# Vector engine's side work in the expert-tile loop: later placement of the last group's routing and the third tile table

A Trainium2 kernel in raw Bass, reviewed for correctness before it was run.

## The reference

~~~python
import numpy as np
import jax
import jax.numpy as jnp
def _softmax(x, axis=-1):
    return jax.nn.softmax(x, axis=axis)
def _gelu(x):
    return jax.nn.gelu(x, approximate=True)
def _silu(x):
    return jax.nn.silu(x)
def _sigmoid(x):
    return jax.nn.sigmoid(x)
def _layernorm(x, axis=-1, eps=1e-05):
    m = jnp.mean(x, axis=axis, keepdims=True)
    v = jnp.var(x, axis=axis, keepdims=True)
    return (x - m) / jnp.sqrt(v + eps)
def _scatter_add(tgt, idx, src, axis=0):
    return tgt.at[idx].add(src)
def _segment_sum(src, seg, n):
    return jax.ops.segment_sum(src, seg, n)
kernel_name = 'mk_seq_postln_d1_jaxref_r8_343fdb'
def setup_inputs(seed: int=0):
    np.random.seed(seed)
    _w = jnp.asarray
    def _L0_attn_setup():
        import jax, jax.numpy as jnp
        import numpy as np
        NUM_HEADS = 16
        HIDDEN = 128
        HEAD_DIM = HIDDEN // NUM_HEADS
        B, L = (2, 256)
        key = jax.random.key(seed)
        ks = jax.random.split(key, 5)
        scale = 1.0 / np.sqrt(HIDDEN)
        return {'x': jax.random.normal(ks[0], (B, L, HIDDEN), dtype=jnp.float32), 'Wq': jax.random.normal(ks[1], (HIDDEN, HIDDEN), dtype=jnp.float32) * scale, 'Wk': jax.random.normal(ks[2], (HIDDEN, HIDDEN), dtype=jnp.float32) * scale, 'Wv': jax.random.normal(ks[3], (HIDDEN, HIDDEN), dtype=jnp.float32) * scale, 'Wo': jax.random.normal(ks[4], (HIDDEN, HIDDEN), dtype=jnp.float32) * scale}
    _L0_attn_in = _L0_attn_setup()
    def _L0_ffn_setup():
        import jax, jax.numpy as jnp
        import numpy as np
        B, L, D = (2, 128, 128)
        HID, E, K = (256, 8, 2)
        key = jax.random.key(seed)
        ks = jax.random.split(key, 4)
        std = 0.02
        return {'x': jax.random.normal(ks[0], (B, L, D), dtype=jnp.float32), 'router_scale': jnp.ones((D,), dtype=jnp.float32), 'router_w': jax.random.normal(ks[1], (D, E), dtype=jnp.float32) * std, 'gating_w': jax.random.normal(ks[2], (E, 2, HID, D), dtype=jnp.float32) * std, 'linear_w': jax.random.normal(ks[3], (E, HID, D), dtype=jnp.float32) * std, 'per_expert_scale': jnp.ones((E,), dtype=jnp.float32)}
    _L0_ffn_in = _L0_ffn_setup()
    _d = {'L0_attn_x': _L0_attn_in['x'], 'L0_attn_Wq': _L0_attn_in['Wq'], 'L0_attn_Wk': _L0_attn_in['Wk'], 'L0_attn_Wv': _L0_attn_in['Wv'], 'L0_attn_Wo': _L0_attn_in['Wo'], 'L0_ffn_router_scale': _L0_ffn_in['router_scale'], 'L0_ffn_router_w': _L0_ffn_in['router_w'], 'L0_ffn_gating_w': _L0_ffn_in['gating_w'], 'L0_ffn_linear_w': _L0_ffn_in['linear_w'], 'L0_ffn_per_expert_scale': _L0_ffn_in['per_expert_scale']}
    _x0 = _d['L0_attn_x']
    _d['L0_attn_x'] = jax.random.normal(jax.random.fold_in(jax.random.key(seed), 1), (1, 2048, 128), dtype=_x0.dtype)
    del _x0
    return _d
def reference(L0_attn_x, L0_attn_Wq, L0_attn_Wk, L0_attn_Wv, L0_attn_Wo, L0_ffn_router_scale, L0_ffn_router_w, L0_ffn_gating_w, L0_ffn_linear_w, L0_ffn_per_expert_scale):
    def _L0_attn_ref(x, Wq, Wk, Wv, Wo):
        import jax, jax.numpy as jnp
        import numpy as np
        NUM_HEADS = 16
        HIDDEN = 128
        HEAD_DIM = HIDDEN // NUM_HEADS
        B, L = (2, 256)
        b, l, _ = x.shape
        q = (x @ Wq.T).reshape(b, l, NUM_HEADS, HEAD_DIM)
        k = (x @ Wk.T).reshape(b, l, NUM_HEADS, HEAD_DIM)
        v = (x @ Wv.T).reshape(b, l, NUM_HEADS, HEAD_DIM)
        q = jax.nn.elu(q) + 1.0
        k = jax.nn.elu(k) + 1.0
        kv = jnp.einsum('blhd,blhe->blhde', k, v)
        kv_cumsum = jnp.cumsum(kv, axis=1)
        k_cumsum = jnp.cumsum(k, axis=1)
        out = jnp.einsum('blhd,blhde->blhe', q, kv_cumsum)
        normalizer = jnp.clip(jnp.einsum('blhd,blhd->blh', q, k_cumsum), 1e-06, None)
        out = out / normalizer[..., None]
        out = out.reshape(b, l, HIDDEN)
        return out @ Wo.T
    def _L0_ffn_ref(x, router_scale, router_w, gating_w, linear_w, per_expert_scale):
        import jax, jax.numpy as jnp
        import numpy as np
        B, L, D = (2, 128, 128)
        HID, E, K = (256, 8, 2)
        d = x.shape[-1]
        var = jnp.mean(jnp.square(x), axis=-1, keepdims=True)
        r_in = x * jax.lax.rsqrt(var + 1e-06)
        r_in = r_in * jax.lax.rsqrt(jnp.array(d, dtype=r_in.dtype)) * router_scale
        logits = jnp.dot(r_in, router_w).astype(jnp.float32)
        probs = jax.nn.softmax(logits, axis=-1)
        _, top_k_idx = jax.lax.top_k(logits, K)
        indicator = jax.nn.one_hot(top_k_idx, probs.shape[-1], dtype=probs.dtype)
        gate_weights = indicator.sum(axis=-2) * probs
        renorm = jnp.sum(gate_weights, axis=-1, keepdims=True)
        renorm = jnp.where(renorm > 0.0, renorm, 1.0)
        weights = probs / renorm
        top_k_w = jnp.take_along_axis(weights, top_k_idx, axis=-1)
        combine = jnp.einsum('blke,blk->ble', indicator, top_k_w)
        combine = combine * per_expert_scale
        gate0 = jnp.einsum('bld,ehd->bleh', x, gating_w[:, 0])
        gate1 = jnp.einsum('bld,ehd->bleh', x, gating_w[:, 1])
        act = jax.nn.gelu(gate0) * gate1
        out = jnp.einsum('bleh,ehd,ble->bld', act, linear_w, combine)
        return out.astype(x.dtype)
    x = L0_attn_x
    x = _layernorm(x + _L0_attn_ref(x, L0_attn_Wq, L0_attn_Wk, L0_attn_Wv, L0_attn_Wo), axis=-1)
    x = _layernorm(x + _L0_ffn_ref(x, L0_ffn_router_scale, L0_ffn_router_w, L0_ffn_gating_w, L0_ffn_linear_w, L0_ffn_per_expert_scale), axis=-1)
    return x
_drawn_inputs = setup_inputs
def setup_inputs(seed=0):
    import zlib
    import numpy as np
    out = dict(_drawn_inputs(seed))
    spreads = {'L0_ffn_router_scale': (1.0, 0.6), 'L0_ffn_per_expert_scale': (1.0, 0.6)}
    factors = {'L0_attn_Wq': 3.459,
     'L0_ffn_router_w': 8.0,
     'L0_ffn_gating_w': 8.0,
     'L0_ffn_linear_w': 8.0}
    for name, (base, spread) in spreads.items():
        noise = np.random.default_rng([zlib.crc32(name.encode()), seed]).standard_normal(out[name].shape)
        drawn = base * np.exp(spread * noise) if base else spread * noise
        out[name] = jnp.asarray(drawn.astype(out[name].dtype))
    for name, factor in factors.items():
        out[name] = (out[name] * factor).astype(out[name].dtype)
    return out
~~~

## The kernel before

This version passed the check below.

Parts that the change does not touch are left out, as marked.

~~~python
from contextlib import ExitStack
import concourse.bass as bass
from concourse import mybir
from concourse.alu_op_type import AluOpType as ALU
F32 = mybir.dt.float32
F32R = mybir.dt.float32r
BF16 = mybir.dt.bfloat16
I32 = mybir.dt.int32
U32 = mybir.dt.uint32
ACT = mybir.ActivationFunctionType
AX = mybir.AxisListType
P = 128
D = 128
T = 2048
CHUNKS = T // P
GROUP = 4
GROUPS = CHUNKS // GROUP
PAIR = 2
PAIRS = CHUNKS // PAIR
PE_PAIRS = (3, 5, 6, 7)
POOL_PAIRS = (1, 2, 4)
V_PAIR = PAIRS - 1
H, HD = 16, 8
HE = HD + 1
KV = H * HE * HD
HEADS = [(0, 6), (6, 12), (12, 16)]
E, K, HID = 8, 2, 256
HB = HID // P
REGION = T + P
SPARE = E * REGION
BUFS = 16
FULL = T * K // P
TILES = FULL + E - 1
QUOTA = [0]
# ... lines 35 to 37 left out
PHASES = len(QUOTA) - 1
MOST = max(b - a for a, b in zip(QUOTA, QUOTA[1:]))
CUM0 = 4
POW_AT, ROWS_AT = 5, 7
NSPARE = TILES - FULL
PADS = E + NSPARE
ROW = D + 2
LN_EPS, RMS_EPS, DEN_MIN = 1e-5, 1e-6, 1e-6
BELOW = -3.0e38
CONST = {}
# ... lines 48 to 52 left out
NCONST = _at
# ... lines 54 to 66 left out
def build(nc, xT, x, wqkv, wo, rw, rscale, pes, gate_w, lin_w, consts, out):
    zbuf = nc.dram_tensor("zbuf", (SPARE + NSPARE * P, ROW), F32, kind="Internal").ap()
    both = nc.dram_tensor("both", (K * T + PADS * P, D), F32, kind="Internal").ap()
    with ExitStack() as ctx:
        def sb(name, shape, dt=F32):
            return ctx.enter_context(nc.sbuf_tensor(name, shape, dt))
        def bank(name, shape):
            return ctx.enter_context(nc.psum_tensor(name, shape, F32))
        def sem(name):
            return ctx.enter_context(nc.semaphore(name))
        C = sb("C", [P, NCONST])
# ... lines 78 to 120 left out
        R = {n: sb("r_" + n, [P, GROUP, E]) for n in ("eq1", "key1", "rest", "eq2", "key2")}
# ... lines 122 to 163 left out
        B = [bank(f"bank{i}", [P, 512]) for i in range(8)]
# ... lines 165 to 767 left out
        def _(ve):
# ... lines 769 to 833 left out
                ve.reciprocal(rden[:, :], den[:, :]).then_inc(rden_done, 1)
                between(7)
                ve.wait_ge(rden_done, n + 1)
                after(ve, oTp_done, n - 1)
                ve.tensor_tensor(o[:, m % 2, :].rearrange("p (h d) -> p h d", d=HD), heads(inter_ps)[:, :, 0:HD],
                                 rden[:, :].unsqueeze(2).to_broadcast([P, H, HD]), ALU.mult).then_inc(o_done, 1)
                between(8)
            def by_token(t):
                return t.unsqueeze(2).to_broadcast([P, GROUP, E])
            def by_rank(t):
                return t.unsqueeze(1).to_broadcast([P, K, GROUP, E])
            def tt(out, a, b, op, last=0):
                st.ready(last)
                st.did(ve.tensor_tensor(out, a, b, op))
            def ts(out, a, s1, s2, op0, op1=None, last=0):
                st.ready(last)
                st.did(ve.tensor_scalar(out, a, s1, s2, op0) if op1 is None else
                       ve.tensor_scalar(out, a, s1, s2, op0, op1))
            def reduce(out, a, op, last=0):
                st.ready(last)
                st.did(ve.tensor_reduce(out, a, AX.X, op))
            def inverse(out, a, last=0):
                st.ready(last)
                st.did(ve.reciprocal(out, a))
            def copy(out, a, last=0):
                st.ready(last)
                st.did(ve.tensor_copy(out, a))
            desc = const("desc").rearrange("p (c e) -> p c e", e=E)
            A = {n: t[:, :, :] for n, t in R.items()} | {n: t[:, :] for n, t in R1.items()}
            def cols(g):
                return slice(GROUP * g, GROUP * g + GROUP)
            def mean(g, a, b):
                ve.wait_ge(y_used, GROUP * g + b)
                c = slice(GROUP * g + a, GROUP * g + b)
                ve.tensor_scalar(negm[:, c], ysum[:, c], -1.0 / D, None, ALU.mult).then_inc(negm_done, 1)
            def mean_and_variance(g, i):
                if i == 1:
                    mean(g, 0, GROUP)
                if i == 4:
                    ve.wait_ge(ssq_done, GROUP * g + GROUP)
                    ts(vare[:, g, 0], ssq[:, cols(g)], 1.0 / D, LN_EPS, ALU.mult, ALU.add)
                if i == 5:
                    inverse(vrec[:, :], vare[:, g, 0])
                if i == 6:
                    tt(vrel[:, :], ssq[:, cols(g)], vrec[:, :], ALU.mult)
                if i == 7:
                    st.ready()
                    ve.tensor_scalar(vare[:, g, 1], vrel[:, :], D * RMS_EPS, None, ALU.add)\
                      .then_inc(vare_done, 1)
            def shifts_of(g):
                ve.wait_ge(root_done, g + 1)
                ve.wait_ge(negm_done, g + 2 if is_last(g) else g + 1)
                ve.tensor_tensor(shift[:, cols(g)], negm[:, cols(g)], root[:, g, 0], ALU.mult)\
                  .then_inc(shift_done, 1)
            def choose(g, i):
                logit = lgs[:, :, :]
                if i == 3:
                    ve.wait_ge(lgs_done, g + 1)
                    reduce(A["m1"], logit, ALU.max)
                if i == 4:
                    tt(A["eq1"], logit, by_token(A["m1"]), ALU.is_equal)
                    tt(A["key1"], A["eq1"], desc, ALU.mult)
                if i == 5:
                    reduce(A["k1"], A["key1"], ALU.max)
                    tt(A["ind1"], desc, by_token(A["k1"]), ALU.is_equal)
                if i == 6:
                    st.ready()
                    st.did(ve.scalar_tensor_tensor(out=A["rest"], in0=A["ind1"], scalar=BELOW, in1=logit,
                                                   op0=ALU.mult, op1=ALU.add))
                    reduce(A["m2"], A["rest"], ALU.max)
                if i == 7:
                    tt(A["eq2"], A["rest"], by_token(A["m2"]), ALU.is_equal)
                    tt(A["key2"], A["eq2"], desc, ALU.mult)
                if i == 8:
                    reduce(A["k2"], A["key2"], ALU.max)
                    tt(A["ind2"], desc, by_token(A["k2"]), ALU.is_equal)
                    tt(A["gap"], A["m2"], A["m1"], ALU.subtract, last=1)
                    st.ready(1)
                    ve.tensor_tensor(ind[:, :].rearrange("p (c e) -> p c e", e=E), A["ind1"], A["ind2"],
                                     ALU.add).then_inc(ind_done, 1)
                    st.ready()
                    ve.tensor_tensor(A["dlog"], A["gap"], root[:, g, 1], ALU.mult).then_inc(dlog_done, 1)
            def weigh_and_place(g, i):
                if i == 2:
                    ve.wait_ge(rank_done, g + 1)
                    ve.wait_ge(ind_done, g + 1)
                    tt(pos12[:, :, :, :],
                       by_rank(rank_of(g)[:, 0:GROUP * E].rearrange("p (c e) -> p c e", e=E)), ind12[:, :, :, :],
                       ALU.mult, last=1)
                    st.ready()
                    ve.tensor_copy(base[:, :], rank_of(g)[:, GROUP * E:]).then_inc(rank_used, 1)
                if i == 3:
                    ve.wait_ge(elog_done, g + 1)
                    ts(A["esum"], A["elog"], 1.0, None, ALU.add)
                    tt(pe12[:, :, :, :], pes_b[:, :].unsqueeze(1).unsqueeze(1).to_broadcast([P, K, GROUP, E]),
                       ind12[:, :, :, :], ALU.mult, last=1)
                if i == 4:
                    inverse(w12[:, 0], A["esum"], last=1)
                    reduce(pe_of[:, :, :], pe12[:, :, :, :], ALU.add, last=1)
                if i == 5:
                    tt(w12[:, 1], w12[:, 0], A["elog"], ALU.mult, last=1)
                if i == 6:
                    tt(rows[:, cols(g), :, D].rearrange("p c r -> p r c"), w12[:, :, :], pe_of[:, :, :], ALU.mult)
                if i == 7:
                    st.ready()
                    ve.tensor_reduce(slot[:, g], pos12[:, :, :, :], AX.X, ALU.max).then_inc(route_done, 1)
            behind = range(GROUP // 2, GROUP)
            def normalise_behind():
                g = GROUPS - 1
                ve.wait_ge(shift_done, GROUPS)
                for i in behind:
                    c = GROUP * g + i
                    ve.tensor_scalar(rows[:, c, :, 0:D],
                                     y[:, c % (2 * GROUP), :].unsqueeze(1).to_broadcast([P, K, D]),
                                     root[:, g, 0, i:i + 1], shift[:, c:c + 1], ALU.mult, ALU.add)\
                      .then_inc(v_z_done, 1)
            def centre(g, i):
                if i == 3:
                    shifts_of(g)
            def table(p, i):
                n = QUOTA[p + 1] - QUOTA[p]
                a, b = CONST["tile"]
                num_t = C[0:1, a:a + n]
                a, b = CONST["row"]
                num_r = C[0:1, a:a + n]
                mine = slice(QUOTA[p], QUOTA[p + 1])
                top = cum[3][:, CUM0:]
                if i == 0:
                    st.ready()
                    st.did(ve.scalar_tensor_tensor(out=nt_i[:, :], in0=base[:, :],
                                                   scalar=float(P - 1 if p == PHASES - 1 else 0), in1=const("ebase"),
                                                   op0=ALU.add, op1=ALU.subtract))
                    tt(moved[:, :], done_rows[:, p, 1:], done_rows[:, p, 0:E], ALU.subtract, last=1)
                    ts(nt_s[:, :], nt_i[:, :], P.bit_length() - 1, None, ALU.arith_shift_right, last=1)
                if i == 1:
                    st.ready()
                    st.did(ve.scalar_tensor_tensor(out=cum[0][:, CUM0:], in0=done_rows[:, p, 0:E], scalar=-1.0 / P,
                                                   in1=nt_s[:, :], op0=ALU.mult, op1=ALU.add))
                    ts(skip0[:, :], cum[0][:, CUM0:], float(-P), float(REGION), ALU.mult, ALU.add)
                    tt(cum[1][:, CUM0:], cum[0][:, CUM0:], cum[0][:, CUM0 - 1:-1], ALU.add, last=1)
                if i == 2:
                    tt(skip[:, :], skip0[:, :], moved[:, :], ALU.add, last=1)
                    tt(cum[2][:, CUM0:], cum[1][:, CUM0:], cum[1][:, CUM0 - 2:-2], ALU.add, last=1)
                    tt(cum[3][:, CUM0:], cum[2][:, CUM0:], cum[2][:, CUM0 - 4:-4], ALU.add)
                if i == 3:
                    tt(past[:, 0:n, :], top[0:1, :].unsqueeze(1).to_broadcast([1, n, E]),
                       num_t.unsqueeze(2).to_broadcast([1, n, E]), ALU.is_le)
                    ts(mcum[:, :], cum[3][:, CUM0 - 1:], float(n), None, ALU.min, last=1)
                if i == 4:
                    tt(pskip[:, 0:n, :], past[:, 0:n, :], skip[0:1, :].unsqueeze(1).to_broadcast([1, n, E]),
                       ALU.mult, last=1)
                    tt(taken[:, :], mcum[:, 1:], mcum[:, 0:E], ALU.subtract, last=1)
                    reduce(te_f[:, 0:n], past[:, 0:n, :], ALU.add, last=2)
                if i == 5:
                    reduce(tr_f[:, 0:n], pskip[:, 0:n, :], ALU.add, last=2)
                    ts(tile_e[:, mine], te_f[:, 0:n], float(E - 1), None, ALU.min, last=1)
                    st.ready(2)
                    st.did(ve.scalar_tensor_tensor(out=done_rows[:, p + 1, 0:E], in0=taken[:, :], scalar=float(P),
                                                   in1=done_rows[:, p, 0:E], op0=ALU.mult, op1=ALU.add))
                    st.ready(1)
                    ve.scalar_tensor_tensor(out=tile_r[:, mine], in0=num_r, scalar=done_rows[0:1, p, 0:1],
                                            in1=tr_f[:, 0:n], op0=ALU.add, op1=ALU.add).then_inc(table_done, 1)
            parts = (mean_and_variance, centre, choose, weigh_and_place)
            def step(g, m, route):
                def between(i):
                    if route == 2 and i == 5 and is_last(g):
                        mean(g, 0, GROUP - 1)
                    if route is not None:
                        parts[route](g - 1, i)
                    if route == 1 and is_last(g) and i >= 3:
                        table(0, i - 3)
                if exists(g, m - 1):
                    attend(g, m - 1, between)
                else:
                    if exists(g, m + 2):
                        features(g, m + 2)
                    if isinstance(g, int) and g == 0 and m == 0:
                        mask_state(0, 0)
                    for i in range(9):
                        if route == 3 and i == 2:
                            mean(g, GROUP - 1, GROUP)
                        if route == 3 and i == 5:
                            mean_and_variance(g, 4)
                        if route == 3 and i == 6:
                            mean_and_variance(g, 5)
                            mean_and_variance(g, 6)
                            mean_and_variance(g, 7)
                        between(i)
            groups(ve, step)
            last = GROUPS - 1
            def beside(k):
                if k == 0:
                    shifts_of(last)
                    normalise_behind()
                if k in (1, 2, 3):
                    table(1, 2 * k - 2)
                    table(1, 2 * k - 1)
                if k in (5, 6, 7):
                    choose(last, 2 * k - 7)
                    choose(last, 2 * k - 6)
                if k in (8, 9, 10):
                    weigh_and_place(last, 2 * k - 14)
                    weigh_and_place(last, 2 * k - 13)
                if k == 10:
                    ve.wait_ge(rank_used, GROUPS)
                    ve.tensor_copy(cnt_i[:, :], base[:, :]).then_inc(cnt_done, 1)
                if 11 <= k < 17:
                    table(2, k - 11)
            def rest_zin(k, b):
                ve.wait_ge(zin_hi_done, k + 1)
                ve.tensor_tensor(zin_lo[:, b % 2, :], zinT_ps[b % 2][:, 0:P], zin_hi[:, b % 2, :].bitcast(F32),
                                 ALU.subtract).then_inc(zin_lo_done, 1)
            def activate(k, b):
                ve.wait_ge(gelu_done, k + 1)
                ve.scalar_tensor_tensor(out=act[:, b % 2, :], in0=gelu[:, b % 2, :], scalar=zin[:, b, D:D + 1],
                                        in1=gate_ps[b % 2][:, HID:2 * HID], op0=ALU.mult, op1=ALU.mult)\
                  .then_inc(act_done, 1)
            def take(k, b):
                ve.wait_ge(yp_done, k + 1)
                ve.tensor_copy(yout[:, b, :], yout_ps(k)).then_inc(yout_done, 1)
            tiles(ve, (0, rest_zin), (3, take), (1, activate), beside=beside)
            ve.wait_ge(v_z_done, GROUP // 2)
            ve.wait_ge(z_done, CHUNKS - GROUP // 2)
            def total(g):
                c = slice(PAIR * g, PAIR * g + PAIR)
                if g in POOL_PAIRS:
                    ve.wait_ge(s1_done, POOL_PAIRS.index(g) + 1)
                else:
                    ve.wait_ge(pl_loaded[g], 16)
                    ve.tensor_tensor(s1[:, c, :], pl[:, c, 0, :], pl[:, c, 1, :], ALU.add).then_inc(s1v_done, 1)
                    ve.wait_ge(s1v_done, sum(h not in PE_PAIRS + POOL_PAIRS for h in range(g + 1)))
                ve.tensor_tensor(s2[:, c, :], s1[:, c, :], z_of(c), ALU.add).then_inc(s2_done, 1)
            def statistics(g):
                if g in PE_PAIRS:
                    ve.wait_ge(sum_done, PE_PAIRS.index(g) + 1)
                else:
                    ve.wait_ge(s2_done, sum(h not in PE_PAIRS for h in range(g + 1)))
                for j in range(PAIR):
                    ve.bn_stats(fstat[:, PAIR * g + j, :], total_of(g)[:, j, :]).then_inc(fstat_done, 1)
            def aggregate(g):
                ve.wait_ge(fstat_done, PAIR * (g + 1))
                for i in range(PAIR * g, PAIR * g + PAIR):
                    ve.bn_aggr(fmv[:, i, :], fstat[:, i, :]).then_inc(fmv_done, 1)
            def variances(g):
                c = slice(PAIR * g, PAIR * g + PAIR)
                ve.wait_ge(fmv_done, PAIR * (g + 1))
                ve.tensor_scalar(fvar[:, c], fmv[:, c, 1], LN_EPS, None, ALU.add).then_inc(fvar_done, 1)
            def shifts(g):
                c = slice(PAIR * g, PAIR * g + PAIR)
                ve.wait_ge(frs_done, g + 1)
                ve.scalar_tensor_tensor(out=fshift[:, c], in0=fmv[:, c, 0], scalar=-1.0, in1=frs[:, c],
                                        op0=ALU.mult, op1=ALU.mult).then_inc(fshift_done, 1)
            for g in range(PAIRS + 2):
                if g < PAIRS and g not in PE_PAIRS:
                    total(g)
                if 1 <= g <= PAIRS:
                    aggregate(g - 1)
                if g < PAIRS:
                    statistics(g)
                if 1 <= g <= PAIRS:
                    variances(g - 1)
                if g >= 2:
                    shifts(g - 2)
            ve.wait_ge(fshift_done, PAIRS)
            for j in range(PAIR):
                i = PAIR * V_PAIR + j
                ve.tensor_scalar(res[:, i, :], total_of(V_PAIR)[:, j, :], frs[:, i:i + 1], fshift[:, i:i + 1],
                                 ALU.mult, ALU.add).then_inc(res_v_done, 1)
def constants():
    import numpy as np
    c = np.zeros((P, NCONST), np.float32)
    i = np.arange(P)
    def put(name, v):
        a, b = CONST[name]
        c[:, a:b] = v
    put("tri", i[:, None] <= i[None, :])
    put("stri", i[:, None] < i[None, :])
    put("ident", np.eye(P))
    put("ones", 1.0)
    put("block", (i[:, None] // HD) == (np.arange(H * HE)[None, :] // HE))
    put("desc", np.tile(E - np.arange(E), GROUP)[None, :])
    put("tok", K * i[:, None] + (K * P * np.arange(CHUNKS)[:, None] + np.arange(K)[None, :]).reshape(1, -1))
    put("ebase", (np.arange(E) * REGION)[None, :])
    put("tile", np.arange(MOST)[None, :])
    put("row", P * np.arange(MOST)[None, :])
    put("euler", np.e)
    put("half", -0.5)
    put("pad", K * T + i[:, None] + P * np.arange(PADS)[None, :])
    return c
def kernel(**inputs):
    import numpy as np
    import concourse.bacc as bacc
    from concourse.bass_utils import run_bass_kernel_spmd
    a = {k: np.asarray(v) for k, v in inputs.items()}
    x = a["L0_attn_x"].reshape(T, D)
    wqkv = np.concatenate([a["L0_attn_Wq"].T, a["L0_attn_Wk"].T, a["L0_attn_Wv"].T], axis=1)
    arrays = {
        "xT": x.T,
        "x": x,
        "wqkv": wqkv,
        "wo": a["L0_attn_Wo"].T,
        "rw": a["L0_ffn_router_w"],
        "rscale": a["L0_ffn_router_scale"].reshape(D, 1),
        "pes": np.broadcast_to(a["L0_ffn_per_expert_scale"].reshape(1, E), (P, E)),
        "gate_w": a["L0_ffn_gating_w"].transpose(3, 0, 1, 2).reshape(D, E * 2 * HID),
        "lin_w": a["L0_ffn_linear_w"].reshape(E, HB, P, D).transpose(2, 0, 1, 3).reshape(P, E * HB * D),
        "consts": constants(),
    }
    arrays = {k: np.ascontiguousarray(v) for k, v in arrays.items()}
    nc = bacc.Bacc("TRN2", target_bir_lowering=False, num_devices=1)
    args = [nc.dram_tensor("in_" + k, v.shape, F32, kind="ExternalInput").ap() for k, v in arrays.items()]
    out = nc.dram_tensor("out_0", (T, D), F32, kind="ExternalOutput").ap()
    build(nc, *args, out)
    r = run_bass_kernel_spmd(nc, [{"in_" + k: v for k, v in arrays.items()}], core_ids=[0])
    return r.results[0]["out_0"].reshape(1, T, D)
~~~

## The change

While the Vector engine works through the expert tiles, it also finishes routing the last token group and builds the last part of the tile table, in slices handed out by `beside(k)`. The change starts the last group's weighing and placing one trip later, at trips 9 to 11. The PE then has a full trip to finish the rank matmul after `choose` ends at trip 7, so Vector should not stall on `rank_done`. The count copy and the six slices of `table(2, ...)` move along by one trip and keep their order.

~~~diff
--- before.py
+++ after.py
@@ -1030,16 +1030,16 @@
                     table(1, 2 * k - 1)
                 if k in (5, 6, 7):
                     choose(last, 2 * k - 7)
                     choose(last, 2 * k - 6)
-                if k in (8, 9, 10):
-                    weigh_and_place(last, 2 * k - 14)
-                    weigh_and_place(last, 2 * k - 13)
-                if k == 10:
+                if k in (9, 10, 11):
+                    weigh_and_place(last, 2 * k - 16)
+                    weigh_and_place(last, 2 * k - 15)
+                if k == 11:
                     ve.wait_ge(rank_used, GROUPS)
                     ve.tensor_copy(cnt_i[:, :], base[:, :]).then_inc(cnt_done, 1)
-                if 11 <= k < 17:
-                    table(2, k - 11)
+                if 12 <= k < 18:
+                    table(2, k - 12)
             def rest_zin(k, b):
                 ve.wait_ge(zin_hi_done, k + 1)
                 ve.tensor_tensor(zin_lo[:, b % 2, :], zinT_ps[b % 2][:, 0:P], zin_hi[:, b % 2, :].bitcast(F32),
                                  ALU.subtract).then_inc(zin_lo_done, 1)
~~~

## The check

The check is the build for the chip, then a run in the instruction-level simulator with its race detector on. The run must end, and the outputs must be finite and agree with the reference within bounds. The ways it can end:

A. it passes
B. a data race: two accesses to the same memory (SBUF, PSUM or DRAM) that nothing orders, a PSUM bank conflict among them
C. a semaphore race: a wait that different increments can meet, or an increment or clear that is not ordered with a wait and can change what the wait sees
D. deadlock or hang: instructions wait on each other for ever, whether the build finds the cycle, the simulator stops, or the run times out
E. NaN or inf turns up in an output or on the way
F. wrong values: finite, but they differ from the reference by more than the check allows
G. a read of memory that was never written or still holds another tile's data, or an access out of bounds
H. the build refuses the kernel: no space, an operand or instruction that the hardware rules do not allow, or a check of the builder such as low-precision accumulation
I. the chip stops the program with an error

## The review, before the run

**Slice arithmetic.** `weigh_and_place(last, 2 * k - 16)` and `2 * k - 15` over k = 9, 10, 11 give i = 2..7, the same six steps as before. `table(2, k - 12)` over k = 12..17 gives i = 0..5. No slice is lost or doubled, so `rank_used`, `route_done`, `cnt_done` and `table_done` receive the same totals.

**Order inside Vector.** `st.ready(last)` counts back over earlier `st.did` instructions. The sequence choose(7), choose(8), weigh 2..7, table 0..5 is unchanged. The tile stages `rest_zin`, `take` and `activate` use their own semaphores, so every `last=1` and `last=2` still skips the same instruction. `base` is copied at k = 9, read into `cnt_i` at k = 11 behind `ve.wait_ge(rank_used, GROUPS)`, and read by table(2, 0) at k = 12. Safe.

**Inputs of the moved work.** `rank_done`, `ind_done` and `elog_done` come from work seeded by choose at k = 7. Waiting for them later cannot hurt.

**Rank PSUM.** The reads of `rank_of(g)` move from k = 8 to k = 9. A PE write that reuses that bank should wait for `rank_used`. If it instead leaned on Vector's trip order, there could be a bank conflict, but the explicit semaphore makes that unlikely.

**Pool.** `route_done` for the last group arrives at k = 11 instead of 10. Vector's trips up to 15 should not need a recycled tile buffer, with `BUFS = 16`. A delayed placement should therefore not close a cycle there.

**Deadline of the third table.** This place deserves the least trust. `table(p, ...)` fills `tile_e[:, mine]` and `tile_r[:, mine]` for tiles `QUOTA[p]` to `QUOTA[p + 1] - 1`. The `QUOTA` lines are not shown, but the bound can be derived.

- A phase before the last can promise only full tiles. With 8 experts, up to 7 tiles' worth of rows can be left in remainders.
- Table 0 runs after two groups are placed: 2 · 4 · 2 = 16 tiles of rows, less 7, gives 9.
- Table 1 runs after three groups: 24 less 7 gives 17.
- `TILES` is 32 + 7 = 39, so `QUOTA` is very likely [0, 9, 17, 39]. Tile 17 is the first tile that needs table 2.

Table 2 publishes with `.then_inc(table_done, 1)` in its slice i = 5. That slice ran at k = 16 and now runs at k = 17.

In the same trip, `(0, rest_zin)` has lag 0 and handles tile 17. It executes `ve.wait_ge(zin_hi_done, k + 1)`, a wait for 18. The eighteenth increment needs tile 17 gathered from `zbuf`, transposed by PE and rounded into `zin_hi`. The gather needs the `tile_r` entry for tile 17, hence the third `table_done`.

If `tiles` runs its stages before `beside(k)`, Vector stops at `rest_zin(17, 1)`. The instruction that would release the gather stands behind that wait in the same in-order stream. The loader waits for `table_done`, PE for the gather, ACT for PE, and Vector for ACT. Data values cannot rescue this, because the loader has no address for tile 17 without the table.

If `tiles` calls `beside(k)` before the stages, slice 5 still precedes the wait. The run then ends correctly, with a longer bubble at tile 17.

The body of `tiles` is left out. Running the tile's critical stages first and the filler work after them is the more natural order. The old limit `11 <= k < 17` also ended exactly one trip before tile 17, which fits a deadline of k = 16. Table 1 ends at k = 3 for tile 9, so it is untouched.

**Values, shapes, memory.** No operand, dtype, shape or buffer changes. If the run ends, the numerics are those of the version that passed.

Chances: A 31%, B 4%, C 2%, D 58%, E 1%, F 1%, G 2%, H 1%, I 0%.

Forecast: D

## The result

The version deadlocked.

~~~text
DeadlockException: Deadlock detected!
simulate(): machine quiescent with 31 timeline(s) still parked — deadlock:
  core 0 I-1950: parked on DeviceAcquire { device: Engine { engine: PE, component: WAIT_STAGE }, role: OTHER, parts: DeviceParts { mask: 65535, mode: 0 } }
  core 0 I-1950: parked on SemWait { wait: SyncWait { sync_type: semaphore, id: 163, ant_name: Some("zin_loaded1"), wait_mode: sem_ge_imm, wait_value: Some(32), wait_reg: None }, receive_overhead_ns: 29 }
  core 0 I-1952: parked on DeviceAcquire { device: Engine { engine: PE, component: WAIT_STAGE }, role: OTHER, parts: DeviceParts { mask: 65535, mode: 0 } }
  core 0 I-302: parked on SemWait { wait: SyncWait { sync_type: semaphore, id: 160, ant_name: Some("table_done"), wait_mode: sem_ge_imm, wait_value: Some(3), wait_reg: None }, receive_overhead_ns: 0 }
  core 0 I-3299: parked on SemWait { wait: SyncWait { sync_type: semaphore, id: 178, ant_name: Some("zinTp_done"), wait_mode: sem_ge_imm, wait_value: Some(18), wait_reg: None }, receive_overhead_ns: 8 }
  core 0 I-3301: parked on DeviceAcquire { device: Engine { engine: Activation, component: WAIT_STAGE }, role: OTHER, parts: DeviceParts { mask: 65535, mode: 0 } }
  core 0 I-3303: parked on DeviceAcquire { device: Engine { engine: Activation, component: WAIT_STAGE }, role: OTHER, parts: DeviceParts { mask: 65535, mode: 0 } }
  core 0 I-3305: parked on DeviceAcquire { device: Engine { engine: Activation, component: WAIT_STAGE }, role: OTHER, parts: DeviceParts { mask: 65535, mode: 0 } }
  core 0 I-3307: parked on DeviceAcquire { device: Engine { engine: Activation, component: WAIT_STAGE }, role: OTHER, parts: DeviceParts { mask: 65535, mode: 0 } }
  core 0 I-3309: parked on DeviceAcquire { device: Engine { engine: Activation, component: WAIT_STAGE }, role: OTHER, parts: DeviceParts { mask: 65535, mode: 0 } }
  core 0 I-3311: parked on DeviceAcquire { device: Engine { engine: Activation, component: WAIT_STAGE }, role: OTHER, parts: DeviceParts { mask: 65535, mode: 0 } }
  core 0 I-3313: parked on DeviceAcquire { device: Engine { engine: Activation, component: WAIT_STAGE }, role: OTHER, parts: DeviceParts { mask: 65535, mode: 0 } }
  core 0 I-3315: parked on DeviceAcquire { device: Engine { engine: Activation, component: WAIT_STAGE }, role: OTHER, parts: DeviceParts { mask: 65535, mode: 0 } }
  core 0 I-3323: parked on DeviceAcquire { device: Engine { engine: Activation, component: ISSUE_QUEUE }, role: OTHER, parts: DeviceParts { mask: 65535, mode: 0 }
~~~

## The repair

A later version passed the same check. Against the failing version:

~~~diff
--- before.py
+++ after.py
@@ -1031,20 +1031,20 @@
                 if k in (5, 6, 7):
                     choose(last, 2 * k - 7)
                     choose(last, 2 * k - 6)
                 if k in (9, 10, 11):
                     weigh_and_place(last, 2 * k - 16)
                     weigh_and_place(last, 2 * k - 15)
                 if k == 11:
                     ve.wait_ge(rank_used, GROUPS)
                     ve.tensor_copy(cnt_i[:, :], base[:, :]).then_inc(cnt_done, 1)
-                if 12 <= k < 18:
-                    table(2, k - 12)
+                if 11 <= k < 17:
+                    table(2, k - 11)
             def rest_zin(k, b):
                 ve.wait_ge(zin_hi_done, k + 1)
                 ve.tensor_tensor(zin_lo[:, b % 2, :], zinT_ps[b % 2][:, 0:P], zin_hi[:, b % 2, :].bitcast(F32),
                                  ALU.subtract).then_inc(zin_lo_done, 1)
             def activate(k, b):
                 ve.wait_ge(gelu_done, k + 1)
                 ve.scalar_tensor_tensor(out=act[:, b % 2, :], in0=gelu[:, b % 2, :], scalar=zin[:, b, D:D + 1],
                                         in1=gate_ps[b % 2][:, HID:2 * HID], op0=ALU.mult, op1=ALU.mult)\
                   .then_inc(act_done, 1)
~~~

## Why

**The lines.** The slices of `table(2, ...)` are handed out by `beside(k)`. The failing version has `if 12 <= k < 18:` followed by `table(2, k - 12)`. Slice i = 5 ends with `.then_inc(table_done, 1)`, the only increment of `table_done` in the printed code. Phases 0, 1 and 2 each make one, so the third comes from slice 5 of phase 2. The version before ran that slice at k = 5 + 11 = 16. The failing version runs it at k = 5 + 12 = 17.

**What the message shows.**

- I-302 waits for `table_done` to reach 3, so the third increment never came.
- I-1950, at the PE, waits for `zin_loaded1` to reach 32. With `BUFS = 16`, tile 17 falls in slot 17 − 16 = 1 as its second load, and two loads of 16 make 32.
- I-3299 waits for `zinTp_done` to reach 18. At one increment per tile, that is tile 17 again.

All three fit tiles 0 to 16 having been served and tile 17 being the first to need the third table. The `QUOTA` lines are not printed, but the same number follows from 24 tiles' worth of rows in three placed groups less up to 7 tiles of remainders.

**Code order on Vector.** Two instructions matter in trip 17:

1. the waiter, `ve.wait_ge(zin_hi_done, k + 1)` in `rest_zin`, which asks for 18;
2. the holder, slice 5 of `table(2, ...)`, which makes the third `table_done` increment.

The result fits the waiter standing first, that is, the stages of a trip issued before its `beside(k)`. Vector then stops at 1 and never reaches 2.

**The ring.** Vector waits for `zin_hi` of tile 17. ACT is stopped on `zinTp_done`, PE on the load of tile 17, and I-302, which by its wait belongs to the gather side, on `table_done`. The last is owed by Vector, behind its own wait. In the version before, slice 5 stood in trip 16, ahead of the wait for 18, so the ring was open.

**The repair.** It changes two lines: `if 11 <= k < 17:` and `table(2, k - 11)`. Slice 5 returns to k = 16. This cures the fault, because the publishing instruction again precedes the wait that depends on it. The number of increments and the wait values are the same as in the failing version.

**What has nothing to do with it.** The repaired version keeps `if k in (9, 10, 11):`, `2 * k - 16`, `2 * k - 15` and `if k == 11:`, and passes. Delaying the last group's weighing, `route_done` and the count copy by a trip is therefore harmless here. At k = 11 the weighing, the `cnt_i` copy and `table(2, 0)` now share a trip, in that code order, so the table still starts after `base` is filled.

**Not settled.** The body of `tiles` is left out, and the listing is cut off and shows no line that names Vector and none on `zin_hi_done`. That Vector stands in `rest_zin`, rather than in another stage of that trip, is inferred. So are the engines of I-302 and I-3299, whose lines name none; the ACT lines from I-3301 on suggest ACT for I-3299. The two passing versions and the failing one do settle that the last slice may run at k = 16 and not at k = 17.

## On a chip

It would hang on a chip too: no increment that could release the ring is ever issued, so the run would end in the runtime's execution timeout (not run). This rests on the code and on the Trainium skill, whose page "Debugging Trainium Hangs" gives an unsatisfiable set of semaphore waits as a usual cause of kernel hangs, and whose page "PSUM — Partial Sum Buffer" calls the VectorE queue strict FIFO.

## The review in hindsight

The review named the fault and chose the right letter. The deciding step was to turn the slice index back into a trip and set it against a deadline: "That slice ran at k = 16 and now runs at k = 17", beside "Tile 17 is the first tile that needs table 2". The derived quota of 17 is borne out by the waits for 18 and 32 in the message.

The review then followed the in-order stream and saw that the releasing instruction "stands behind that wait". The remaining doubt, whether `tiles` calls `beside(k)` before or after its stages, could not be closed from the printed lines. It was stated openly and weighed with a second clue, the old limit ending one trip before tile 17.

Its clearing of the delayed weighing and count copy also held: the repaired version keeps both and passes.

## What to carry to other kernels

When filler work on an in-order engine is moved to a later trip, find each semaphore it publishes and the first wait on the same engine that depends on that publication through other engines. Work out the trip of both in numbers: the publishing instruction must come first in code order, and within one trip the order of stages and filler decides. Equal counts of increments and waits, and an unchanged order among the moved pieces, do not show this; here both held and the run still deadlocked.
